# A change to a kernel

A Trainium2 kernel in raw Bass. Each change is traced through the code before it is run; then its result is given, and at the end why.

## The inputs

From the reference program:

~~~python
kernel_name = 'mk_xattn_ffn_d2_seqx_r4_1d689b'
~~~

The reference program's inputs, by name, type and shape:

~~~text
x: float32 [4, 1024, 256]
ctx_1024: float32 [4, 77, 256]
mask_BxSxS2_ff0: float32 [4, 1024, 77]
L0_xattn_Wq: float32 [256, 256]
L0_xattn_bq: float32 [256]
L0_xattn_Wk: float32 [256, 256]
L0_xattn_bk: float32 [256]
L0_xattn_Wv: float32 [256, 256]
L0_xattn_bv: float32 [256]
L0_xattn_Wo: float32 [256, 256]
L0_xattn_bo: float32 [256]
L0_ffn_proj_w: float32 [6, 256]
L0_ffn_anchors: float32 [6, 6]
L0_ffn_routing_temp: float32 []
L0_ffn_w1: float32 [6, 256, 128]
L0_ffn_w2: float32 [6, 128, 256]
L1_xattn_w_q: float32 [256, 256]
L1_xattn_w_kv: float32 [256, 32]
L1_xattn_w_concat: float32 [256, 256]
L1_ffn_w1: float32 [256, 1024]
L1_ffn_b1: float32 [1024]
L1_ffn_w2: float32 [1024, 256]
L1_ffn_b2: float32 [256]
~~~

## The kernel

This version passes the check below. Parts that the changes do not touch are left out, as marked.

~~~python
import concourse.bass as bass
from concourse import mybir
from contextlib import ExitStack
F32 = mybir.dt.float32
F32R = mybir.dt.float32r
I32 = mybir.dt.int32
ALU = mybir.AluOpType
ACT = mybir.ActivationFunctionType
AX = mybir.AxisListType
B, S, D = 4, 1024, 256
T = 77
H, DH = 16, 16
P = 128
# ... lines 14 to 20 stand in the diff
F = 1024
FC = F // P
EPS = 1e-5
TO_256TH = 1.5 * 2.0 ** 15
SEGMENT = 0.25
SEG_BITS = 63
def need(eng, sem, value):
    if isinstance(value, int) and value <= 0:
        return
    eng.wait_ge(sem, value)
class Chain:
    def __init__(self, eng, sem, per_block):
        self.eng, self.sem, self.per, self.n, self.base = eng, sem, per_block, 0, 0
    def block(self, g):
        self.resume(g, 0)
    def resume(self, g, n):
        self.base, self.n = g * self.per, n
    def put(self, ins):
        ins.then_inc(self.sem, 1)
        self.n += 1
    def wait(self):
        self.eng.wait_ge(self.sem, self.base + self.n)
def fill(nc, pool, cleared, fills):
# ... lines 44 to 59 stand in the diff
        self.nc, self.x, self.ident, self.ps_t = nc, x, ident, ps_t
        self.xn = sb(name + "xn", [P, NT, D], F32)
        self.stats = sb(name + "stats", [P, NT, 6], F32)
        self.mv = sb(name + "mv", [P, NT, 2], F32)
# ... lines 64 to 67 left out
        self.xh = sb(name + "xh", [P, slots, C, N], F32R)
        self.xl = sb(name + "xl", [P, slots, C, N], F32R)
# ... lines 70 to 77 left out
    def moments(self, dve, chain, n):
# ... lines 79 to 88 left out
        nc.vector.tensor_scalar(self.var[:], self.mv[:, :, 1:2], EPS, None, ALU.add).then_inc(self.var_ready, 1)
# ... lines 90 to 92 left out
    def invert(self, pool, n):
        pool.wait_ge(self.var_ready, n + 1)
        self.nc.gpsimd.tensor_tensor(self.rstd[:], self.var[:], self.minus_half[:], ALU.pow).then_inc(self.rstd_ready, 1)
    def norm(self, dve, n):
        need(dve, self.turned, C * n)
        dve.wait_ge(self.rstd_ready, n + 1)
        for t in range(NT):
            tile = self.x[:, bass.ds(n * NT + t, 1), :]
            last = self.nc.vector.tensor_scalar(self.xn[:, t:t + 1, :], tile, self.mv[:, t, 0:1], self.rstd[:, t, :],
                                                ALU.subtract, ALU.mult)
        last.then_inc(self.normed, 1)
    def turn(self, pe, n, c):
        for t in range(NT):
            last = self.nc.tensor.transpose(self.ps_t[c][:, t * P:(t + 1) * P],
                                            self.xn[:, t, c * P:(c + 1) * P], self.ident[:, :])
        last.then_inc(self.turned, 1)
    def lead(self, act, n, slot, c):
        act.wait_ge(self.turned, C * n + c + 1)
        self.nc.scalar.activation(self.xh[:, slot % self.slots, c, :], self.ps_t[c][:, :], ACT.Copy).then_inc(self.xh_ready, 1)
    def rest(self, dve, n, slot, c):
        dve.wait_ge(self.xh_ready, C * n + c + 1)
        self.nc.vector.tensor_tensor(self.xl[:, slot % self.slots, c, :], self.ps_t[c][:, :],
                                     self.xh[:, slot % self.slots, c, :].bitcast(F32), ALU.subtract).then_inc(self.xl_ready, 1)
    def project(self, out, wh, wl, cols, slot):
        ops = [(w[:, c, cols], x[:, slot % self.slots, c, :]) for c in range(C) for w, x in
               ((wh, self.xh), (wl, self.xh), (wh, self.xl))]
        for k, (w, x) in enumerate(ops):
            last = self.nc.tensor.matmul(out, w, x, start=(k == 0), stop=(k == len(ops) - 1))
        return last
def attention(nc, x, ident, ps, name, mask, ctx_t, wq, wk, wv, wo, bq, bk, bv, bo, headsel, minus, ident4):
    with ExitStack() as stack:
        def sb(n, shape, dt):
            return stack.enter_context(nc.sbuf_tensor(name + n, shape, dt))
        def sem(n):
            return stack.enter_context(nc.semaphore(name + n))
        W, X, SC, NUM, DEN = ps[0:2], ps[2:4], ps[4:6], ps[6], ps[7]
        cm = Common(nc, sb, sem, "", x, ident, W, 1)
        cols = sb("cols", [P, 2, C], F32)
        wqh, wql = sb("wqh", [P, C, D], F32R), sb("wql", [P, C, D], F32R)
        woh, wol = sb("woh", [P, C, D], F32R), sb("wol", [P, C, D], F32R)
# ... lines 133 to 155 stand in the diff
            ctx = sb1("ctx", [P, C, B * T], F32)
            wraw = [sb1(f"wraw{i}", [P, C, D], F32) for i in range(4)]
            rows = sb1("rows", [1, 2, D], F32)
            hsel = sb1("hsel", [P, HC], F32)
            msel = sb1("msel", [P, 2], F32)
# ... lines 161 to 167 stand in the diff
        mask_in = sem("mask_in")
        mask_ready = sem("mask_ready")
        split = sem("split")
        kv_done = sem("kv_done")
        kt_ready = sem("kt_ready")
        k_stacked = sem("k_stacked")
        k_stacked_a = sem("k_stacked_a")
        kst_ready = sem("kst_ready")
# ... lines 176 to 178 left out
        ql_ready = sem("ql_ready")
        max_scores = sem("max_scores")
        max_taken = sem("max_taken")
        mt_done = sem("mt_done")
        mt_ready = sem("mt_ready")
        stacked = [sem(f"stacked{c}") for c in range(C)]
        scores = sem("scores")
# ... lines 186 to 191 stand in the diff
        out_done = sem("out_done")
        added = sem("added")
        setup_chain = sem("setup_chain")
# ... lines 195 to 201 stand in the diff
        def _(sp):
            loads = [(ctx[:], ctx_t.rearrange("(c p) n -> p c n", p=P)), (hsel[:], headsel), (msel[:], minus)]
            loads += [(wraw[i][:], w.rearrange("(c p) n -> p c n", p=P)) for i, w in enumerate((wk, wv, wq, wo))]
            if mask is not None:
                sp.wait_ge(cleared, 2)
                loads += [(rows[:, 0, :], bv), (rows[:, 1, :], bo), (cols[:, 0, :], bq), (cols[:, 1, :], bk),
                          (id4f[:], ident4)]
            for dst, src in loads:
                sp.dma_start(dst, src).then_inc(loaded, 16)
            def load_mask(n, slot):
                if mask is not None:
                    start = at(sp, n * N)
                    need(sp, mask_ready, 2 * (n - 1))
                    sp.dma_start(mraw[:, slot, :], mask[:, bass.ds(start, N)]).then_inc(mask_in, 16)
            def stack_queries(n, slot, c):
                if c == 0:
                    need(sp, scores, H * (n - 1))
                sp.wait_ge(qh_ready, C * n + c + 1)
                for pair in range(PAIRS):
                    for k in range(2):
                        sp.dma_start(qst[32 * k:32 * k + 32, slot, c * PAIRS + pair, :].bitcast(F32),
                                     qh[32 * pair:32 * pair + 32, c, :].bitcast(F32)).then_inc(stacked[c], 16)
                sp.wait_ge(ql_ready, C * n + c + 1)
                for pair in range(PAIRS):
                    sp.dma_start(qst[64:96, slot, c * PAIRS + pair, :].bitcast(F32),
                                 ql[32 * pair:32 * pair + 32, c, :].bitcast(F32)).then_inc(stacked[c], 16)
            def stack_maxima(n, slot):
                sp.wait_ge(mt_ready, n + 1)
                for c in range(C):
                    for par in range(2):
# ... lines 232 to 254 stand in the diff
            nc.gpsimd.memset(qst[:].bitcast(F32), 0.0).then_inc(qst_clear, 1)
            def values(b):
                nc.gpsimd.tensor_copy(vst[:], vall[:, bass.ds(b, 1), :, :, :]).then_inc(vst_ready, 1)
            def mask_parts(n, slot):
# ... lines 259 to 280 stand in the diff
            for c in range(1, C):
                for h in range(HC):
                    r = slice(32 * (h // 2), 32 * (h // 2) + 32)
                    for k, part in enumerate((kh, kl, kh)):
                        last = nc.scalar.activation(kall[32 * k:32 * k + 32, c * HC + h, :], part[r, c, :].bitcast(F32),
                                                    ACT.Copy, scale=hsel[r, h:h + 1])
            last.then_inc(k_stacked_a, 1)
            def leading(n, c):
                act.wait_ge(q_done, C * n + c + 1)
                need(act, stacked[c], STACK_INC * n)
                nc.scalar.activation(qh[:, c, :], W[c][:, :], ACT.Identity,
                                     bias=cols[:, 0, c:c + 1]).then_inc(qh_ready, 1)
            def maxima(n):
# ... lines 294 to 317 stand in the diff
            def done():
                chain.wait()
            dve.wait_ge(loaded, 16 * (12 if mask is not None else 7))
            dve.wait_ge(cleared, FILLS)
# ... lines 322 to 325 left out
            if mask is not None:
# ... lines 327 to 347 left out
            for h in range(HC):
                r = slice(32 * (h // 2), 32 * (h // 2) + 32)
                for k, part in enumerate((kh, kl, kh)):
                    nc.vector.tensor_scalar(kall[32 * k:32 * k + 32, h, :], part[r, 0, :].bitcast(F32), hsel[r, h:h + 1], None,
                                            ALU.mult)
            for c in range(C):
                for h in range(HC):
                    nc.vector.tensor_scalar(kblk[:, c, :, h, :], kh[:, c, :].bitcast(F32).rearrange("p (b t) -> p b t", b=B),
                                            hsel[:, h:h + 1], None, ALU.mult)
            for b in range(B):
# ... lines 358 to 369 stand in the diff
                dve.wait_ge(qh_ready, C * n + c + 1)
                need(dve, stacked[c], STACK_INC * n)
                nc.vector.scalar_tensor_tensor(ql[:, c, :], W[c][:, :], cols[:, 0, c:c + 1],
                                               qh[:, c, :].bitcast(F32),
                                               ALU.add, ALU.subtract).then_inc(ql_ready, 1)
            def take_maxima(n, units):
                for u in units:
                    dve.wait_ge(max_scores, 16 * n + u + 1)
                    if u == 0:
                        need(dve, mt_done, n)
                    nc.vector.reduce_max(mx[:, u // 4, 4 * (u % 4):4 * (u % 4) + 4],
# ... lines 381 to 386 stand in the diff
                nc.vector.tensor_tensor(o[:], NUM[:, :], rden[:], ALU.mult).then_inc(o_ready, 1)
                dve.wait_ge(o_ready, C * g + c + 1)
                need(dve, out_done, 2 * g)
                tail.put(nc.vector.tensor_copy(oh[:, c, :], o[:]))
                tail.wait()
                nc.vector.tensor_tensor(ol[:, c, :], o[:], oh[:, c, :].bitcast(F32), ALU.subtract).then_inc(ol_ready, 1)
            def add(g):
                for k in range(2):
                    dve.wait_ge(out_done, 2 * g + k + 1)
                    tiles = x[:, bass.ds(g * NT + 2 * k, 2), :]
# ... lines 397 to 429 stand in the diff
            pe.wait_ge(cleared, FILLS)
            for c in range(C):
                for k in range(C):
                    last = nc.tensor.matmul(W[c][:, 0:B * T], wraw[0][:, k, c * P:(c + 1) * P], ctx[:, k, :],
                                            start=(k == 0), stop=(k == C - 1))
                last.then_inc(kv_done, 1)
            for b in range(B):
                out = (X + SC)[b][0:T, 0:D]
                for k in range(C):
                    nc.tensor.matmul(out, ctx[:, k, b * T:(b + 1) * T], wraw[1][:, k, :], start=(k == 0), stop=False)
                nc.tensor.matmul(out, ones_row[:, :], rows[:, 0, :], start=False, stop=True).then_inc(kv_done, 1)
            pe.wait_ge(split, 1)
# ... lines 442 to 451 stand in the diff
                cm.project(W[c][:, :], wqh, wql, slice(c * P, (c + 1) * P), 0).then_inc(q_done, 1)
# ... lines 453 to 459 stand in the diff
                last = nc.tensor.matmul(bank, qh[:, c, tile], keys, start=True, stop=(mask is None))
                if mask is not None:
                    pe.wait_ge(mask_ready, 2 * n + 1)
                    last = nc.tensor.matmul(bank, mh[:, slot, tile], id4[:, :], start=False, stop=True)
# ... lines 464 to 479 stand in the diff
                                        start=True, stop=(mask is None))
                if mask is not None:
                    pe.wait_ge(mask_ready, 2 * (g + 1))
                    nc.tensor.matmul(out, id4[:, 0:T], mh[:, parity, :], start=False, stop=False)
                    last = nc.tensor.matmul(out, id4[:, 0:T], ml[:, parity, :], start=False, stop=True)
                last.then_inc(scores, 1)
            def weigh(g, batch, group):
                c, par = divmod(group, 2)
                if group == 0:
                    pe.wait_ge(vst_ready, batch + 1)
                if par == 0:
                    need(pe, o_ready, C * g + c)
                pe.wait_ge(probs, H * g + 4 * (group + 1))
                for bank in (NUM, DEN):
                    for k in range(4):
                        w = vst[:, 0, c * PAIRS + k, par, :] if bank is NUM else ones2[:, par, :]
                        last = nc.tensor.matmul(bank[32 * k:32 * k + 32, :], w, pt[:, group % 2, k, :],
                                                start=(par == 0), stop=(par == 1))
# ... lines 498 to 508 stand in the diff
                    for c in range(C):
                        for a, w in ((oh, woh), (oh, wol), (ol, woh)):
# ... lines 511 to 541 stand in the diff
            return stack.enter_context(nc.sbuf_tensor("moe_" + n, shape, dt))
        def sem(n):
            return stack.enter_context(nc.semaphore("moe_" + n))
        W, HID, OUT, RZ, RD = ps[0:2], ps[2:4], ps[4:6], ps[6], ps[7]
        cm = Common(nc, sb, sem, "", x, ident, W, 2)
# ... lines 547 to 564 left out
        cleared = sem("cleared")
# ... lines 566 to 578 left out
        added = sem("added")
        setup_chain = sem("setup_chain")
        r_chain = sem("r_chain")
        block = stack.enter_context(nc.Block())
        @block.sync
        def _(sp):
            for dst, src in ((w1raw[:], w1.rearrange("(c p) n -> p c n", p=P)), (w2raw[:], w2),
                             (projf[:], proj_t.rearrange("(c p) n -> p c n", p=P)), (anchors[:], anchors_t),
                             (tempc[:], temp)):
                sp.dma_start(dst, src).then_inc(loaded, 16)
        @block.gpsimd
        def _(pool):
# ... lines 591 to 593 left out
            def step(g, parity, batch):
                if not is_last(g):
                    cm.invert(pool, g + 1)
                if not is_last(g):
                    power(g + 1)
# ... lines 599 to 604 left out
        def _(act):
# ... lines 606 to 615 left out
            def step(g, parity, batch):
                for e in range(E):
                    gelu(g, e)
                    if e in (2, 3) and not is_last(g):
                        cm.lead(act, g + 1, 1 - parity, e - 2)
                    if e == 4 and not is_last(g):
                        squash(g + 1)
# ... lines 623 to 627 left out
        def _(dve):
            setup = Chain(dve, setup_chain, 0)
            ln = Chain(dve, cm.ln_chain, 2 * NT)
# ... lines 631 to 644 left out
            dve.wait_ge(cleared, 2)
# ... lines 646 to 675 left out
            def rest(g, e):
                dve.wait_ge(hh_ready, E * g + e + 1)
                need(dve, out_done, 2 * (E * g + e - 1))
                nc.vector.tensor_tensor(hl[:, e % 2, :], h[:, e % 2, :], hh[:, e % 2, :].bitcast(F32),
                                        ALU.subtract).then_inc(hl_ready, 1)
            def add(g, slot, e):
                for k in range(2):
                    dve.wait_ge(out_done, 2 * (E * g + e) + k + 1)
                    need(dve, added, 2 * (E * g + e) + k - 1)
                    for t in range(2):
                        tile = x[:, bass.ds(g * NT + 2 * k + t, 1), :]
                        part = OUT[k][:, t * D:(t + 1) * D].rearrange("p (t d) -> p t d", t=1)
                        last = nc.vector.scalar_tensor_tensor(tile, part, weight[:, slot, 2 * k + t, e:e + 1], tile,
                                                              ALU.mult, ALU.add)
                    last.then_inc(added, 1)
            def step(g, parity, batch):
# ... lines 692 to 713 left out
        def _(pe):
            def turn(n, c):
                pe.wait_ge(cm.normed, n + 1)
                need(pe, cm.xl_ready, C * (n - 1) + c + 1)
                cm.turn(pe, n, c)
            def project(n, slot):
                pe.wait_ge(cm.xl_ready, C * (n + 1))
                need(pe, q_ready, n)
                cm.project(RZ[0:E, :], ph, pl, slice(0, E), slot).then_inc(z_done, 1)
            def compare(n):
                pe.wait_ge(q_ready, n + 1)
                need(pe, logit_ready, n)
                for t in range(NT):
                    last = nc.tensor.matmul(RD[:, t * E:(t + 1) * E], q[:, t * P:(t + 1) * P], anchors[:, :],
                                            start=True, stop=True)
                last.then_inc(dot_done, 1)
            def hidden(g, parity, e):
                pe.wait_ge(cm.xl_ready, C * (g + 1))
                need(pe, hh_ready, E * g + e - 1)
                cm.project(HID[e % 2][:, :], w1h, w1l, slice(e * DE, (e + 1) * DE), parity).then_inc(hid_done, 1)
            def output(g, e):
                pe.wait_ge(hl_ready, E * g + e + 1)
                for k in range(2):
                    need(pe, added, 2 * (E * g + e - 1) + k + 1)
                    for t in range(2):
                        tile = slice((2 * k + t) * P, (2 * k + t + 1) * P)
                        for j, (a, w) in enumerate(((hh, w2h), (hh, w2l), (hl, w2h))):
                            last = nc.tensor.matmul(OUT[k][:, t * D:(t + 1) * D], a[:, e % 2, tile], w[:, e, :],
                                                    start=(j == 0), stop=(j == 2))
                    last.then_inc(out_done, 1)
            def step(g, parity, batch):
# ... lines 745 to 761 left out
def mlp(nc, x, ident, ps, w1, b1, w2, b2, out):
    with ExitStack() as stack:
        def sb(n, shape, dt):
            return stack.enter_context(nc.sbuf_tensor("mlp_" + n, shape, dt))
        def sem(n):
            return stack.enter_context(nc.semaphore("mlp_" + n))
        W, HID, OUT = ps[0:2], ps[2:4], ps[4:8]
        cm = Common(nc, sb, sem, "", x, ident, W, 2)
# ... lines 770 to 788 left out
        cleared = sem("cleared")
# ... lines 790 to 802 left out
        added = sem("added")
        stored = sem("stored")
        setup_chain = sem("setup_chain")
        block = stack.enter_context(nc.Block())
# ... lines 807 to 811 left out
        def _(sp):
            for dst, src in ((w1raw[:], w1.rearrange("(c p) n -> p c n", p=P)), (w2raw[:], w2), (b1c[:], b1), (b2f[:], b2)):
                sp.dma_start(dst, src).then_inc(loaded, 16)
            def store(g, parity, batch):
                start = at(sp, g * NT)
                sp.wait_ge(added, 2 * (g + 1))
                sp.dma_start(out[:, bass.ds(start, NT), :], x[:, bass.ds(start, NT), :]).then_inc(stored, 16)
            run_steps(sp, store)
            sp.wait_ge(stored, 16 * BLOCKS)
        @block.gpsimd
        def _(pool):
# ... lines 823 to 827 left out
            def step(g, parity, batch):
                for c in range(FC):
                    k = g * FC + c
                    pool.wait_ge(g_ready, k + 1)
                    need(pool, part_ready, k - 1)
                    nc.gpsimd.tensor_tensor(rise[:, c % 2, :], g1[:, c % R, :], g0[:, c % R, :],
                                            ALU.subtract).then_inc(rise_ready, 1)
                    if c == 1 and not is_last(g):
                        cm.invert(pool, g + 1)
            run_steps(pool, step)
        @block.scalar
        def _(act):
            act.wait_ge(cleared, 2)
# ... lines 841 to 846 left out
            def leading(k, c):
                act.wait_ge(y_ready, k + 1)
                need(act, yl_ready, k - 1)
                nc.scalar.activation(yr[:, c % 2, :], y[:, c % 2, :], ACT.Copy, bias=TO_256TH).then_inc(yr_ready, 1)
                act.wait_ge(yr_ready, k + 1)
                need(act, used, k - R + 1)
                nc.scalar.activation(yh[:, c % R, :], yr[:, c % 2, :], ACT.Identity,
                                     bias=shift[:, 0:1]).then_inc(yh_ready, 1)
            def round_output(g, parity):
                act.wait_ge(used, FC * (g + 1))
                need(act, added, 2 * g)
                for k in range(2):
                    nc.scalar.activation(r[:, k, :, :].rearrange("p t d -> p (t d)"), OUT[2 * parity + k][:, :],
                                         ACT.Copy, bias=TO_256TH).then_inc(r_ready, 1)
            def step(g, parity, batch):
                for c in range(FC):
                    gelus(g * FC + c, c)
                    mid = chunks(g, c, MID)
                    if mid:
                        leading(*mid)
                    if c == USE + 1 and not (isinstance(g, int) and g == 0):
                        round_output(g - 1, 1 - parity)
                    if c in (5, 6) and not is_last(g):
                        cm.lead(act, g + 1, 1 - parity, c - 5)
# ... lines 871 to 877 left out
        def _(dve):
            setup = Chain(dve, setup_chain, 0)
            ln = Chain(dve, cm.ln_chain, 2 * NT)
# ... lines 881 to 883 left out
            dve.wait_ge(cleared, 6)
# ... lines 885 to 896 left out
            def early(k, c):
                dve.wait_ge(hid_done, k + 1)
                nc.vector.tensor_scalar(v[:, c % 2, :], HID[c % 2][:, :], b1c[:, c:c + 1], TO_256TH, ALU.add,
                                        ALU.add).then_inc(v_ready, 1)
# ... lines 901 to 907 left out
            def interpolate(k, c):
# ... lines 909 to 913 left out
                nc.vector.tensor_tensor(y[:, c % 2, :], part[:, c % 2, :], g0[:, c % R, :],
                                        ALU.add).then_inc(y_ready, 1)
            def rest(k, c):
                dve.wait_ge(yh_ready, k + 1)
                need(dve, used, k - R + 1)
                nc.vector.scalar_tensor_tensor(yl[:, c % R, :], yr[:, c % 2, :], TO_256TH,
                                               yh[:, c % R, :].bitcast(F32),
                                               ALU.subtract, ALU.subtract).then_inc(yl_ready, 1)
            def add(g):
                for k in range(2):
                    dve.wait_ge(r_ready, 2 * g + k + 1)
                    tiles = x[:, bass.ds(g * NT + 2 * k, 2), :]
                    nc.vector.scalar_tensor_tensor(tiles, r[:, k, :, :], TO_256TH, tiles, ALU.subtract,
                                                   ALU.add).then_inc(added, 1)
            def step(g, parity, batch):
# ... lines 929 to 951 left out
        def _(pe):
            def turn(n, c):
                pe.wait_ge(cm.normed, n + 1)
                need(pe, cm.xl_ready, C * (n - 1) + c + 1)
                cm.turn(pe, n, c)
            def hidden(k, g, parity, c):
                pe.wait_ge(cm.xl_ready, C * (g + 1))
                need(pe, v_ready, k - 1)
                cm.project(HID[c % 2][:, :], w1h, w1l, slice(c * P, (c + 1) * P), parity).then_inc(hid_done, 1)
            def output(k, g, slot, c):
# ... lines 962 to 967 left out
                for t in range(NT):
                    for a, w in ((yh, w2h), (yh, w2l), (yl, w2h)):
                        last = nc.tensor.matmul(OUT[2 * slot + t // 2][:, t % 2 * D:(t % 2 + 1) * D],
                                                a[:, c % R, t * P:(t + 1) * P], w[:, c, :], start=False,
                                                stop=(c == FC - 1 and t % 2 == 1 and a is yl))
                last.then_inc(used, 1)
            def step(g, parity, batch):
                for c in range(FC):
                    hidden(g * FC + c, g, parity, c)
                    use = chunks(g, c, USE)
                    if use:
                        output(use[0], g if c >= USE else g - 1, parity if c >= USE else 1 - parity, use[1])
                    if c in (4, 5) and not is_last(g):
                        turn(g + 1, c - 4)
# ... lines 982 to 988 left out
def build(nc, x_in, ctx_t, mask_t, a, ident_in, headsel, minus, ident4, out):
    with ExitStack() as stack:
        x = stack.enter_context(nc.sbuf_tensor("x", [P, BLOCKS * NT, D], F32))
        ident = stack.enter_context(nc.sbuf_tensor("ident", [P, P], F32))
        ps = [stack.enter_context(nc.psum_tensor(f"bank{i}", [P, N], F32)) for i in range(8)]
        x_loaded = stack.enter_context(nc.semaphore("x_loaded"))
        with nc.Block() as block:
            @block.sync
            def _(sp):
                sp.dma_start(ident[:], ident_in).then_inc(x_loaded, 16)
                for b in range(B):
                    tiles = slice(b * 2 * NT, (b + 1) * 2 * NT)
                    sp.dma_start(x[:, tiles, :], x_in[:, tiles, :]).then_inc(x_loaded, 16)
                sp.wait_ge(x_loaded, 16 * (B + 1))
# ... lines 1003 to 1008 left out
def kernel(x, ctx_1024, mask_BxSxS2_ff0, L0_xattn_Wq, L0_xattn_bq, L0_xattn_Wk, L0_xattn_bk, L0_xattn_Wv, L0_xattn_bv,
# ... lines 1010 to 1016 left out
    def column(a):
        return arr(np.asarray(a).reshape(-1, P).T)
    w_kv = np.asarray(L1_xattn_w_kv)
    partition = np.arange(P)
    minus = np.zeros((P, 2), np.float32)
    minus[96, 0] = minus[97, 1] = -1.0
    named = {
        "x": arr(np.asarray(x).reshape(BLOCKS * NT, P, D).transpose(1, 0, 2)),
        "ctx": arr(np.asarray(ctx_1024).reshape(B * T, D).T),
        "mask": arr(np.asarray(mask_BxSxS2_ff0).reshape(B * S, T).T),
# ... lines 1027 to 1033 stand in the diff
        "wv0": arr(np.asarray(L0_xattn_Wv).T), "wo0": arr(np.asarray(L0_xattn_Wo).T),
        "bq0": column(L0_xattn_bq), "bk0": column(L0_xattn_bk),
        "bv0": arr(L0_xattn_bv).reshape(1, D), "bo0": arr(L0_xattn_bo).reshape(1, D),
        "proj": arr(np.asarray(L0_ffn_proj_w).T), "anchors": arr(np.asarray(L0_ffn_anchors).T),
        "temp": arr(np.broadcast_to(np.asarray(L0_ffn_routing_temp).reshape(1, 1), (P, 1))),
        "moe_w1": arr(np.asarray(L0_ffn_w1).transpose(1, 0, 2).reshape(D, E * DE)),
        "moe_w2": arr(np.asarray(L0_ffn_w2).transpose(1, 0, 2)),
        "wq1": arr(L1_xattn_w_q), "wk1": arr(np.tile(w_kv[:, :DH], (1, H))), "wv1": arr(np.tile(w_kv[:, DH:], (1, H))),
# ... lines 1042 to 1053 left out
~~~

## The check

Each version is built for the chip and then run in the instruction-level simulator with its race detector on. The run must end, and the outputs must be finite and agree with the reference within bounds. A version can fail by a data race, a semaphore race, a deadlock, NaN or inf, wrong values, a read of memory that it has not written, or a refusal by the build. The simulator fills memory that was never written with NaN and refuses most reads of bytes that still belong to an earlier tile.

## Change 1, to the kernel above

~~~diff
--- before.py
+++ after.py
@@ -14,7 +14,6 @@
 N = 512
 NT = N // P
 BLOCKS = B * S // N
-LOOPS = (BLOCKS - 2) // 2
 C = D // P
 HC = H // C
 E, DE = 6, 128
@@ -44,16 +43,20 @@
     for n, (ap, value) in enumerate(fills):
         nc.gpsimd.memset(ap, value).then_inc(cleared, 1)
         pool.wait_ge(cleared, n + 1)
-def run_steps(eng, step):
+def run_steps(eng, step, ahead=1):
+    trips = (BLOCKS - 1 - ahead) // 2
     step(0, 0, 0)
-    with eng.Fori(0, LOOPS) as it:
+    with eng.Fori(0, trips) as it:
         step(it * 2 + 1, 1, it)
         step(it * 2 + 2, 0, it + 1)
-    step(BLOCKS - 1, 1, B - 1)
+    for g in range(2 * trips + 1, BLOCKS):
+        step(g, g % 2, g // 2)
 def at(eng, place):
     return place if isinstance(place, int) else eng.snap(place)
+def exists(g):
+    return not isinstance(g, int) or 0 <= g < BLOCKS
 def is_last(g):
-    return isinstance(g, int) and g == BLOCKS - 1
+    return not exists(g + 1)
 class Common:
     def __init__(self, nc, sb, sem, name, x, ident, ps_t, slots):
         self.slots = slots
@@ -133,23 +136,23 @@
         kblk = sb("kblk", [P, C, B, HC, T], F32R)
         kall = sb("kall", [P, H, B * T], F32R)
         kst = sb("kst", [P, H, T], F32R)
-        vall = sb("vall", [T, B, H // 2, 2, 32], F32)
-        vst = sb("vst", [T, 1, H // 2, 2, 32], F32)
-        ones2 = sb("ones2", [T, 2, 32], F32)
+        vall = sb("vall", [P, B, H // 2, 2, 32], F32)
+        vst = sb("vst", [P, 1, H // 2, 2, 32], F32)
+        ones2 = sb("ones2", [P, 2, 32], F32)
         bias = sb("bias", [64, 2, D], F32R)
         ones64f, ones64 = sb("ones64f", [64, P], F32), sb("ones64", [64, P], F32R)
         qh, ql = sb("qh", [P, C, N], F32R), sb("ql", [P, C, N], F32R)
         mx = sb("mx", [P, NT, H], F32)
         mt = sb("mt", [H, N], F32R)
-        pt = sb("pt", [T, 2, 4, N], F32)
+        pt = sb("pt", [P, 2, 4, N], F32)
         rden = sb("rden", [P, N], F32)
         o = sb("o", [P, N], F32)
         oh, ol = sb("oh", [P, C, N], F32R), sb("ol", [P, C, N], F32R)
         if mask is not None:
             mraw = sb("mraw", [T, 2, N], F32)
             zero = sb("zero", [T, 1], F32)
-            mh, ml = sb("mh", [T, 2, N], F32R), sb("ml", [T, 2, N], F32R)
-            id4 = sb("id4", [T, 4 * T], F32R)
+            mh, ml = sb("mh", [P, 2, N], F32R), sb("ml", [P, 2, N], F32R)
+            id4 = sb("id4", [P, 4 * T], F32R)
         with ExitStack() as setup:
             def sb1(n, shape, dt):
                 return setup.enter_context(nc.sbuf_tensor(name + n, shape, dt))
@@ -161,7 +164,7 @@
             ones_row = sb1("ones_row", [1, T], F32)
             kt = sb1("kt", [P, C, B * T], F32)
             kh, kl = sb1("kh", [P, C, B * T], F32R), sb1("kl", [P, C, B * T], F32R)
-            id4f = sb1("id4f", [T, 4 * T], F32)
+            id4f = sb1("id4f", [P, 4 * T], F32)
         qst = sb("qst", [P, 2, H // 2, N], F32R)
         loaded = sem("loaded")
         cleared = sem("cleared")
@@ -186,6 +189,7 @@
         probs = sem("probs")
         pv_group = sem("pv_group")
         qst_clear = sem("qst_clear")
+        pt_clear = sem("pt_clear")
         o_ready = sem("o_ready")
         oh_ready = sem("oh_ready")
         ol_ready = sem("ol_ready")
@@ -195,7 +199,7 @@
         b_chain = sem("b_chain")
         PAIRS = HC // 2
         COPIES = 3
-        FILLS = 13 if mask is not None else 12
+        FILLS = 15 if mask is not None else 12
         STACK_INC = 16 * (COPIES * PAIRS + 2)
         block = stack.enter_context(nc.Block())
         @block.sync
@@ -232,23 +236,27 @@
                         sp.dma_start(qst[96 + par:97 + par, slot, c * PAIRS:(c + 1) * PAIRS, :].bitcast(F32),
                                      mt[c * HC + par:(c + 1) * HC:2, :].bitcast(F32)).then_inc(stacked[c], 16)
             def prepare(n, slot):
-                load_mask(n, slot)
                 for c in range(C):
                     stack_queries(n, slot, c)
                 stack_maxima(n, slot)
             def step(g, parity, batch):
-                if not is_last(g):
+                if exists(g + 2):
+                    load_mask(g + 2, parity)
+                if exists(g + 1):
                     prepare(g + 1, 1 - parity)
+            for n in range(2):
+                load_mask(n, n)
             sp.wait_ge(qst_clear, 1)
             prepare(0, 0)
-            run_steps(sp, step)
+            run_steps(sp, step, ahead=2)
         @block.gpsimd
         def _(pool):
             cm.constants(pool)
             fills = [(cols[:], 0.0), (rows[:], 0.0), (ones_row[:], 1.0), (ones64f[:], 0.0), (kall[:].bitcast(F32), 0.0),
-                     (vall[:], 0.0), (ones2[:], 0.0), (ones2[:, 0, 0:DH], 1.0), (ones2[:, 1, DH:32], 1.0),
+                     (vall[:], 0.0), (ones2[:], 0.0), (ones2[0:T, 0, 0:DH], 1.0), (ones2[0:T, 1, DH:32], 1.0),
                      (bias[:].bitcast(F32), 0.0), (ones64f[0:1, :], 1.0), (ones64f[32:33, :], 1.0)]
-            fill(nc, pool, cleared, fills + ([(zero[:], 0.0)] if mask is not None else []))
+            fill(nc, pool, cleared, fills + ([(zero[:], 0.0), (mh[64:P, :, :].bitcast(F32), 0.0), (ml[64:P, :, :].bitcast(F32), 0.0)]
+                                              if mask is not None else []))
             pool.wait_ge(k_stacked, 1)
             pool.wait_ge(k_stacked_a, 1)
             pool.wait_ge(split, 1)
@@ -259,22 +267,24 @@
                 if mask is not None:
                     pool.wait_ge(mask_in, 16 * (n + 1))
                     need(pool, scores, H * (n - 1))
-                    nc.gpsimd.tensor_tensor(mh[:, slot, :], mraw[:, slot, :], zero[:].to_broadcast([T, N]),
+                    nc.gpsimd.tensor_tensor(mh[0:T, slot, :], mraw[:, slot, :], zero[:].to_broadcast([T, N]),
                                             ALU.add).then_inc(mask_ready, 1)
                     pool.wait_ge(mask_ready, 2 * n + 1)
-                    nc.gpsimd.tensor_tensor(ml[:, slot, :], mraw[:, slot, :], mh[:, slot, :].bitcast(F32),
+                    nc.gpsimd.tensor_tensor(ml[0:T, slot, :], mraw[:, slot, :], mh[0:T, slot, :].bitcast(F32),
                                             ALU.subtract).then_inc(mask_ready, 1)
             def step(g, parity, batch):
-                if not is_last(g):
-                    cm.invert(pool, g + 1)
+                if exists(g + 1):
                     mask_parts(g + 1, 1 - parity)
-                    if parity == 1:
-                        pool.wait_ge(pv_group, 4 * (g + 1))
-                        values(batch + 1)
+                if exists(g + 2):
+                    cm.invert(pool, g + 2)
+                if parity == 0 and exists(g - 1):
+                    pool.wait_ge(pv_group, 4 * g)
+                    values(batch)
             values(0)
             cm.invert(pool, 0)
             mask_parts(0, 0)
-            run_steps(pool, step)
+            cm.invert(pool, 1)
+            run_steps(pool, step, ahead=2)
         @block.scalar
         def _(act):
             act.wait_ge(kt_ready, 1)
@@ -294,24 +304,29 @@
                 act.wait_ge(mt_done, n + 1)
                 need(act, stacked[0], STACK_INC * n)
                 need(act, stacked[1], STACK_INC * n)
-                nc.scalar.activation(mt[:], W[0][0:H, :], ACT.Copy).then_inc(mt_ready, 1)
+                nc.scalar.activation(mt[:], X[0][0:H, :], ACT.Copy).then_inc(mt_ready, 1)
             def exp(g, h):
                 act.wait_ge(scores, H * g + h + 1)
                 need(act, pv_group, 4 * g + h // 4 - 1)
-                nc.scalar.activation(pt[:, h // 4 % 2, h % 4, :], SC[h % 2][0:T, :], ACT.Exp).then_inc(probs, 1)
-            def prepare(n, after=None):
-                work = {3: lambda: cm.lead(act, n, 0, 0), 5: lambda: cm.lead(act, n, 0, 1),
-                        8: lambda: leading(n, 0), 9: lambda: leading(n, 1), 15: lambda: maxima(n)}
-                for k, w in work.items():
-                    if after is None or k == after:
-                        w()
+                nc.scalar.activation(pt[0:T, h // 4 % 2, h % 4, :], SC[h % 2][0:T, :], ACT.Exp).then_inc(probs, 1)
             def step(g, parity, batch):
                 for h in range(H):
                     exp(g, h)
-                    if not is_last(g):
-                        prepare(g + 1, h)
-            prepare(0)
-            run_steps(act, step)
+                    if h < C and exists(g + 1):
+                        leading(g + 1, h)
+                    if h in (8, 9) and exists(g + 2):
+                        cm.lead(act, g + 2, 0, h - 8)
+                    if h == 12 and exists(g + 1):
+                        maxima(g + 1)
+            for c in range(C):
+                cm.lead(act, 0, 0, c)
+            for c in range(C):
+                leading(0, c)
+            for c in range(C):
+                cm.lead(act, 1, 0, c)
+            maxima(0)
+            act.wait_ge(pt_clear, 1)
+            run_steps(act, step, ahead=2)
         @block.vector
         def _(dve):
             chain = Chain(dve, setup_chain, 0)
@@ -358,12 +373,13 @@
                 dve.wait_ge(kv_done, C + b + 1)
                 v = (X + SC)[b][0:T, 0:D].rearrange("t (g q d) -> t g q d", q=2, d=DH)
                 for par in range(2):
-                    last = nc.vector.tensor_copy(vall[:, b, :, par, par * DH:(par + 1) * DH], v[:, :, par, :])
+                    last = nc.vector.tensor_copy(vall[0:T, b, :, par, par * DH:(par + 1) * DH], v[:, :, par, :])
             last.then_inc(k_stacked, 1)
             dve.wait_ge(k_stacked, 1)
             dve.wait_ge(k_stacked_a, 1)
-            def keys(b):
-                nc.vector.tensor_copy(kst[:], kall[:, :, bass.ds(b * T, T)].bitcast(F32)).then_inc(kst_ready, 1)
+            def keys(b, c):
+                heads = slice(c * HC, (c + 1) * HC)
+                nc.vector.tensor_copy(kst[:, heads, :], kall[:, heads, bass.ds(b * T, T)].bitcast(F32)).then_inc(kst_ready, 1)
             ln = Chain(dve, cm.ln_chain, 2 * NT)
             tail = Chain(dve, b_chain, 2 * C)
             def rest(n, c):
@@ -381,6 +397,7 @@
                                          X[u % 2][:, 0:4 * T].rearrange("p (h t) -> p h t", h=4),
                                          AX.X).then_inc(max_taken, 1)
             def quotient(g, c):
+                tail.resume(g, C * c)
                 dve.wait_ge(pv_group, 4 * g + 2 * (c + 1))
                 tail.put(nc.vector.reciprocal(rden[:], DEN[:, :]))
                 tail.wait()
@@ -397,33 +414,50 @@
                     nc.vector.tensor_tensor(tiles, tiles, W[k][:, :].rearrange("p (t d) -> p t d", t=2),
                                             ALU.add).then_inc(added, 1)
             def step(g, parity, batch):
-                tail.block(g)
-                n = g + 1
-                if not is_last(g):
-                    cm.moments(dve, ln, n)
-                    cm.norm(dve, n)
-                    cm.rest(dve, n, 0, 0)
-                    cm.rest(dve, n, 0, 1)
+                n, m = g + 1, g + 2
+                if exists(m):
+                    cm.moments(dve, ln, m)
+                if exists(g - 1):
+                    quotient(g - 1, 1)
+                if exists(n):
                     rest(n, 0)
                     rest(n, 1)
-                    take_maxima(n, range(8))
+                if exists(m):
+                    cm.norm(dve, m)
+                if exists(n):
+                    take_maxima(n, range(0, 6))
+                if exists(g - 1):
+                    add(g - 1)
+                if exists(n):
+                    take_maxima(n, range(6, 14))
+                if exists(m):
+                    cm.rest(dve, m, 0, 0)
+                if exists(n):
+                    take_maxima(n, range(14, 16))
+                if exists(m):
+                    cm.rest(dve, m, 0, 1)
                 quotient(g, 0)
-                if not is_last(g):
-                    take_maxima(n, range(8, 16))
-                quotient(g, 1)
-                if parity == 1 and not is_last(g):
-                    dve.wait_ge(scores, H * (g + 1))
-                    keys(batch + 1)
-                add(g)
-            keys(0)
+                if parity == 1 and exists(n):
+                    for c in range(C):
+                        dve.wait_ge(scores, H * g + HC * (c + 1))
+                        keys(batch + 1, c)
+            nc.vector.memset(pt[64:P, :, :, :], 0.0).then_inc(pt_clear, 1)
+            for c in range(C):
+                keys(0, c)
             cm.moments(dve, ln, 0)
             cm.norm(dve, 0)
             for c in range(C):
                 cm.rest(dve, 0, 0, c)
             for c in range(C):
                 rest(0, c)
+            cm.moments(dve, ln, 1)
+            cm.norm(dve, 1)
+            for c in range(C):
+                cm.rest(dve, 1, 0, c)
             take_maxima(0, range(16))
-            run_steps(dve, step)
+            run_steps(dve, step, ahead=2)
+            quotient(BLOCKS - 1, 1)
+            add(BLOCKS - 1)
         @block.tensor
         def _(pe):
             pe.wait_ge(loaded, 16 * (12 if mask is not None else 7))
@@ -442,10 +476,8 @@
             pe.wait_ge(k_stacked, 1)
             def turn(n, c):
                 pe.wait_ge(cm.normed, n + 1)
-                if c == 0:
-                    need(pe, mt_ready, n)
-                need(pe, ql_ready, C * n)
-                need(pe, added, 2 * (n - 2) + c + 1)
+                need(pe, ql_ready, C * (n - 1) + c + 1)
+                need(pe, added, 2 * (n - 3) + c + 1)
                 cm.turn(pe, n, c)
             def queries(n, c):
                 pe.wait_ge(cm.xl_ready, C * n + C)
@@ -453,7 +485,10 @@
             def max_unit(n, slot, batch, u):
                 t, c, half = u // 4, u % 4 // 2, u % 2
                 pe.wait_ge(qh_ready, C * n + c + 1)
-                need(pe, max_taken, 16 * n + u - 1)
+                if u == 0:
+                    need(pe, mt_ready, n)
+                else:
+                    need(pe, max_taken, 16 * n + u - 1)
                 bank = X[u % 2][:, 0:4 * T]
                 tile = slice(t * P, (t + 1) * P)
                 keys = kblk[:, c, bass.ds(batch, 1), 4 * half:4 * half + 4, :]
@@ -464,16 +499,15 @@
                 last.then_inc(max_scores, 1)
             def turn_maxima(n):
                 pe.wait_ge(max_taken, 16 * (n + 1))
-                pe.wait_ge(ql_ready, C * n + 1)
                 for t in range(NT):
-                    last = nc.tensor.transpose(W[0][0:H, t * P:(t + 1) * P], mx[:, t, :], ident[:, :])
+                    last = nc.tensor.transpose(X[0][0:H, t * P:(t + 1) * P], mx[:, t, :], ident[:, :])
                 last.then_inc(mt_done, 1)
             def score(g, parity, batch, i):
                 c, par, k = i // HC, i // 4 % 2, i % 4
                 if i % HC == 0:
                     pe.wait_ge(stacked[c], STACK_INC * (g + 1))
-                if i == 0:
-                    pe.wait_ge(kst_ready, batch + 1)
+                if i % HC == 0:
+                    pe.wait_ge(kst_ready, C * batch + c + 1)
                 need(pe, probs, H * g + i - 1)
                 out = SC[i % 2][0:T, :]
                 last = nc.tensor.matmul(out, kst[:, c * HC + 2 * k + par, :], qst[:, parity, c * PAIRS + k, :],
@@ -498,11 +532,10 @@
                 last.then_inc(pv_group, 1)
             def output(g, k):
                 pe.wait_ge(ol_ready, C * (g + 1))
-                n = g if is_last(g) else g + 1
-                if k == 0:
-                    pe.wait_ge(mt_ready, n + 1)
-                pe.wait_ge(ql_ready, C * (n + 1))
-                need(pe, added, 2 * (g - 1) + k + 1)
+                if exists(g + 2):
+                    pe.wait_ge(ql_ready, C * (g + 2) + k + 1)
+                else:
+                    pe.wait_ge(added, 2 * (g - 1) + k + 1)
                 nc.tensor.matmul(W[k][:, :], ones64[:, :], bias[:].rearrange("r k d -> r (k d)"), start=True, stop=False)
                 for t in range(2):
                     tile = slice((2 * k + t) * P, (2 * k + t + 1) * P)
@@ -511,31 +544,39 @@
                             last = nc.tensor.matmul(W[k][:, t * D:(t + 1) * D], a[:, c, tile], w[:, c, :], start=False,
                                                     stop=(t == 1 and c == C - 1 and a is ol))
                 last.then_inc(out_done, 1)
-            def prepare(n, slot, batch):
-                yield 1, lambda: turn(n, 0)
-                yield 3, lambda: turn(n, 1)
-                yield 6, lambda: queries(n, 0)
-                yield 7, lambda: queries(n, 1)
-                for u in range(16):
-                    yield 8 + u // 2, lambda u=u: max_unit(n, slot, batch, u)
-            def step(g, parity, batch):
-                beside = [] if is_last(g) else list(prepare(g + 1, 1 - parity, batch + 1 if parity else batch))
+            def step(g, parity, batch):
+                slot = 1 - parity
+                next_batch = batch + 1 if parity else batch
                 for i in range(H):
                     score(g, parity, batch, i)
-                    for place, work in beside:
-                        if place == i:
-                            work()
+                    if i < C and exists(g + 1):
+                        queries(g + 1, i)
+                    if i == 1 and exists(g - 1):
+                        weigh(g - 1, batch if parity else batch - 1, 3)
+                    if i in (3, 4, 5, 6, 7, 8, 9, 10) and exists(g + 1):
+                        for u in (2 * (i - 3), 2 * (i - 3) + 1):
+                            max_unit(g + 1, slot, next_batch, u)
+                    if i in (5, 6) and exists(g - 1):
+                        output(g - 1, i - 5)
+                    if i in (9, 10) and exists(g + 2):
+                        turn(g + 2, i - 9)
+                    if i == 12 and exists(g + 1):
+                        turn_maxima(g + 1)
                     if i % 4 == 1 and i > 4:
                         weigh(g, batch, i // 4 - 1)
-                weigh(g, batch, 3)
-                if not is_last(g):
-                    turn_maxima(g + 1)
-                for k in range(2):
-                    output(g, k)
-            for _, work in prepare(0, 0, 0):
-                work()
+            for c in range(C):
+                turn(0, c)
+            for c in range(C):
+                queries(0, c)
+            for c in range(C):
+                turn(1, c)
+            for u in range(16):
+                max_unit(0, 0, 0, u)
             turn_maxima(0)
-            run_steps(pe, step)
+            run_steps(pe, step, ahead=2)
+            weigh(BLOCKS - 1, B - 1, 3)
+            for k in range(2):
+                output(BLOCKS - 1, k)
 def experts(nc, x, ident, ps, proj_t, anchors_t, temp, w1, w2):
     with ExitStack() as stack:
         def sb(n, shape, dt):
@@ -1027,7 +1068,7 @@
         "ident": np.eye(P, dtype=np.float32),
         "headsel": (partition[:, None] // DH == np.arange(HC)[None, :]).astype(np.float32),
         "minus": minus,
-        "ident4": np.tile(np.eye(T, dtype=np.float32), (1, 4)),
+        "ident4": np.tile(np.eye(P, T, dtype=np.float32), (1, 4)),
     }
     weights = {
         "wq0": arr(np.asarray(L0_xattn_Wq).T), "wk0": arr(np.asarray(L0_xattn_Wk).T),
~~~

### Trace

1. Hunks in order.
- `run_steps` gains `ahead`; `exists` is new, and `is_last` now uses it.
- `vall`, `vst`, `ones2`, `pt`, `mh`, `ml`, `id4`, `id4f` grow from T to P partitions. `pt_clear` is new; FILLS becomes 15.
- SP: masks are loaded two blocks ahead, with loads 0 and 1 before the steps.
- Pool: more fills, writes to `0:T`, `invert(g+2)`, and `values(batch)` on even steps.
- ACT: `maxima` reads X[0]; the order of leads changes.
- DVE: `keys` is split by c, `quotient` resumes its chain, the step is reordered, a `pt` memset and an epilogue are added.
- PE: `turn`, `max_unit`, `turn_maxima`, `score` and `output` have changed waits; the step is reordered with an epilogue. `ident4` becomes `np.eye(P, T)` tiled.

2. Loop coverage. BLOCKS = 4*1024/512 = 8. With ahead=2, trips = 5//2 = 2: step 0, loop steps 1..4, then 5, 6, 7. The loop's largest g+2 is 6 and its smallest g-1 is 0, so a symbolic `exists` returning True is right. With ahead=1, trips = 3: 0, 1..6, 7, as before.

3. Are the new partitions 77..127 written before K=128 matmuls read them? `vall` and `ones2` are filled whole, and `vst` is copied whole. `mh` and `ml` get 64:P zeroed, with rows 64..76 overwritten later by Pool, which itself waited on `cleared`. `id4f` is loaded from a 128-row array; its copy into `id4` stands in unprinted lines. `pt[64:P]` is zeroed by DVE, ACT waits `pt_clear` before any `exp`, and PE waits `probs`. Starts at 64 with 64 rows stay inside the tensors. Fills are 12+3 = 15, equal to FILLS. Bytes per partition do not grow.

4. Bank W. Per step g, PE writes `queries(g+1,c)` at i=0,1, `output(g-1,k)` at 5,6 and `turn(g+2,c)` at 9,10.
- Queries wait `xl_ready` C*n+C, so both readers of the turn are done.
- Output waits `ql_ready` C*(g'+2)+k+1 with g'=g-1, exactly `rest(g+1,k)`, which itself waited `qh_ready`.
- Turn n=g+2 waits `added` 2*(n-3)+c+1 = 2*(g-1)+c+1, the add of that output.
- At g=7, output(6) has no g'+2 and waits `added` 11+k, meaning add(5). Output(7) waits 13+k, add(6).
Each handover has its reader's count.

5. Bank X. `turn_maxima` writes X[0] after `max_taken` 16*(n+1). The next block's u=0 waits `mt_ready` n, so ACT has read the previous block's maxima. u=1 waits `max_taken` 16n. Closed.

6. Single-slot `xh`, `xl`, `xn`. `lead(g+2)` waits `turned`, which PE raises after queries(g+1); the Trainium skill (TensorE page) states that matmuls complete in program order. `norm(m)` waits `turned` 2*(g+2), the turns through g+1. These hold.

7. Could step g deadlock? DVE begins with moments(g+2), then `quotient(g-1,1)` needing `pv_group` 4g. PE gives that by `weigh(g-1,...,3)` at i=1, needing `probs` 16g, already implied by score(g,1). Exp(4) needs 4g, so that is met too. `take_maxima` 0..5 gives count 16n+6, and max_unit(7) at i=6 needs 16n+6, so output(g-1,1) is reached and add(g-1) proceeds. Takes 6..13 permit units through 15; turn(g+2,0) at i=9 feeds ACT's lead after exp(8), then `cm.rest(m,0)`. Takes 14,15 precede `cm.rest(m,1)`, and turn_maxima at i=12 has its 16. Weigh group 2 at i=13 needs `o_ready` 2g+1 from `quotient(g,0)`, whose `pv_group` 4g+2 came at i=9 and `out_done` 2g at i=6. No cycle appears.

8. Chain counts. Each quotient puts two increments; per block 4. `resume(g, C*c)` starts at 4g+2c. In step g, quotient(g-1,1) ends at 4g and quotient(g,0) begins there. Step 7 and the epilogue fit too.

9. `kst` and `vst`. `keys(b,c)` waits `scores` H*g+8*(c+1), after that half was read; PE waits 2*batch+c+1. `values(batch)` on even g waits `pv_group` 4g, after weigh(g-1,3), and weigh(g,0) waits batch+1. Correct.

10. `mask_in`: can one wait be met by two loads? SP runs `for n in range(2): load_mask(n, n)`. The guard is `need(sp, mask_ready, 2 * (n - 1))`, which is -2 and 0, so both are skipped. Two DMAs are issued back to back, each `.then_inc(mask_in, 16)`. Pool then runs `pool.wait_ge(mask_in, 16 * (n + 1))`, with value 16 for n=0, and reads `mraw[:, 0, :]`. Nothing orders load 0's completion before load 1's. The Trainium skill (DMA page) says the 16 is a sum of separate engine completions, that completion on an issuing engine is not FIFO, and that two DMAs in flight on one semaphore let such a wait pass before the first has landed.

11. Did the earlier arrangement have the same overlap? There, load n followed prepare(n-1), whose `stack_maxima` waits `mt_ready` n. That follows `max_unit(n-1)`, which waits `mask_ready` 2(n-1)+1, itself after `mask_in` 16n. Only one load was ever in flight. Now that order is gone.

12. Middle trip: at g=1, SP issues load_mask(3, 1) after `mask_ready` 4, meaning masks 0 and 1 are split. Load 2 was issued in step 0, and its consumer wait `mask_in` >= 48 is in Pool's step 1. SP's `mt_ready` 2 from prepare(1) does not imply load 2 finished. Loads 2 and 3 can both raise the count toward 48. The data slots themselves are reused safely: load n needs 2(n-1), so parts n-2 are done. The fault is the ambiguous count, with a read of `mraw` that may precede its own DMA as the consequence.

13. Weighing. Banks, chain counts, zeroed rows and progress all hold by the printed waits. The ambiguous `mask_in` wait stands at the first block of the masked layer, before any later consumer. It is expected to be reported as a semaphore race, with a data race on `mraw` as the second form. The remaining doubt is whether the detector treats same-queue DMA increments as ordered; the chip facts give no such order.

Verdict before the run: it fails with a semaphore race (chance of passing: 20 in 100).

### Result

The version failed with a semaphore race.

~~~text
SemaphoreRace: Pool (I-382) waits for semaphore $111 l0_mask_in >= 16, which can be met by SP (I-86) (incremented it to 16) and also by SP (I-87) (incremented it to 32): on hardware the wait may pass after either.
~~~

## Trying a fix

Step 10 found it: Pool's I-382 is the wait for 16 on `l0_mask_in`, SP's I-86 and I-87 likely loads 0 and 1. A repair must count each `mraw` slot separately; waiting between loads would give up the look-ahead. Step 12's loads 2 and 3 are mended too.

~~~diff
--- before.py
+++ after.py
@@ -169,5 +169,5 @@
         loaded = sem("loaded")
         cleared = sem("cleared")
-        mask_in = sem("mask_in")
+        mask_in = [sem(f"mask_in{s}") for s in range(2)]
         mask_ready = sem("mask_ready")
         split = sem("split")
@@ -217,5 +217,5 @@
                     start = at(sp, n * N)
                     need(sp, mask_ready, 2 * (n - 1))
-                    sp.dma_start(mraw[:, slot, :], mask[:, bass.ds(start, N)]).then_inc(mask_in, 16)
+                    sp.dma_start(mraw[:, slot, :], mask[:, bass.ds(start, N)]).then_inc(mask_in[slot], 16)
             def stack_queries(n, slot, c):
                 if c == 0:
@@ -266,5 +266,5 @@
             def mask_parts(n, slot):
                 if mask is not None:
-                    pool.wait_ge(mask_in, 16 * (n + 1))
+                    pool.wait_ge(mask_in[slot], 8 * (n - slot) + 16)
                     need(pool, scores, H * (n - 1))
                     nc.gpsimd.tensor_tensor(mh[0:T, slot, :], mraw[:, slot, :], zero[:].to_broadcast([T, N]),
~~~

Slot 0 counts 16, 32, 48, 64 for masks 0, 2, 4, 6, and slot 1 the same for 1, 3, 5, 7, as `8 * (n - slot) + 16` gives. Load n+2 waits `mask_ready` 2n+2, after Pool's wait for load n, so each semaphore has one load in flight. One more semaphore is taken, and a left-out line could name `mask_in`. A second fault in the reordered steps, hidden until now, is the larger risk. Chance of passing: 82 in 100.

The patched version passed the check.

The pass confirms that one count per `mraw` slot closes the race: load n+2 follows Pool's wait for load n through `mask_ready` 2n+2. It does not test step 12's pair alone, and the patched version was not run on a chip. The patch cures the fault and keeps both early loads, for one more semaphore. The first try's "waiting between loads would give up the look-ahead" goes too far: that would end the overlap of loads, yet each load could still be issued ahead of the block that uses it, so a count per slot is one repair and not the only one.

## Why change 1 failed

The deciding rule comes from the Trainium skill's DMA page: up to 16 engines finish separately, so with two loads in flight one shared semaphore can reach the count before the first load has landed. The second load's increments are ordered neither after the wait nor after the increments it counts. Before the change, the order in step 11 put load n after Pool's wait for load n-1. A chip could be harmed, since Pool could read stale `mraw` bytes; the failing version was not run on one.

The trace in hindsight. Step 10 decided it, and step 11 correctly named the old order that had protected it. Step 12's later overlap, loads 2 and 3 toward 48, follows from the printed code but is not in the message and was not run alone; the patched version still lets those two loads overlap, but each raises its own semaphore. Step 3 rested on a left-out line for the copy into `id4`. The result settles the doubt in step 13: the checker does not treat the increments of these two DMAs from one issuing engine as ordered. Step 13's second form, a data race on `mraw`, was not reported.

To carry over. When a change lets DMA loads be issued further ahead, recount how many are in flight on each completion semaphore, and work out the values of the guards for the first loads, since a guard of zero or less here emits no wait. With two in flight on one semaphore, a wait for the first load's 16 does not show that the first load has landed.
